# Rework of how the GpSimd engine builds the batch-ownership mask: full-partition selects, then a fold on the Vector engine

A Trainium2 kernel in raw Bass, reviewed for correctness before it was run.

## The reference

~~~python
import numpy as np
import jax
import jax.numpy as jnp
def _softmax(x, axis=-1):
    return jax.nn.softmax(x, axis=axis)
def _gelu(x):
    return jax.nn.gelu(x, approximate=True)
def _silu(x):
    return jax.nn.silu(x)
def _sigmoid(x):
    return jax.nn.sigmoid(x)
def _layernorm(x, axis=-1, eps=1e-05):
    m = jnp.mean(x, axis=axis, keepdims=True)
    v = jnp.var(x, axis=axis, keepdims=True)
    return (x - m) / jnp.sqrt(v + eps)
def _scatter_add(tgt, idx, src, axis=0):
    return tgt.at[idx].add(src)
def _segment_sum(src, seg, n):
    return jax.ops.segment_sum(src, seg, n)
kernel_name = 'mk_cond_resid_d2_seqx_r8_bca9c8'
def setup_inputs(seed: int=0):
    np.random.seed(seed)
    _w = jnp.asarray
    def _rec_inputs():
        import jax
        import jax.numpy as jnp
        _rk = jax.random.key(seed)
        x = -0.000125 + 0.9999 * jax.random.normal(jax.random.fold_in(_rk, 1), (64, 32, 512), jnp.float32)
        _lenS = 32 - jax.random.randint(jax.random.fold_in(_rk, 7), (64,), 0, max(1, 32 // 4) + 1, jnp.int32)
        _lenS2 = 32 - jax.random.randint(jax.random.fold_in(_rk, 8), (64,), 0, max(1, 32 // 4) + 1, jnp.int32)
        itok_B_6_15 = jax.random.randint(jax.random.fold_in(_rk, 11), (64,), 6, 16, jnp.int32)
        itok_B_0_23 = jax.random.randint(jax.random.fold_in(_rk, 12), (64,), 0, 24, jnp.int32)
        return (x, itok_B_6_15, itok_B_0_23)
    x, itok_B_6_15, itok_B_0_23 = _rec_inputs()
    def _L0_cond_setup():
        import jax, jax.numpy as jnp
        import numpy as np
        B, S, D_IN, D_OUT = (4, 256, 512, 512)
        RANK, MAX_LORAS = (16, 32)
        key = jax.random.key(seed)
        ks = jax.random.split(key, 6)
        x = jax.random.normal(ks[0], (B, S, D_IN), dtype=jnp.float32)
        adapter_ids = jax.random.randint(ks[1], (B,), 0, MAX_LORAS)
        base_weight = jax.random.normal(ks[2], (D_OUT, D_IN), dtype=jnp.float32) * D_IN ** (-0.5)
        base_bias = jax.random.normal(ks[3], (D_OUT,), dtype=jnp.float32) * 0.01
        lora_A_w = jax.random.normal(ks[4], (MAX_LORAS, RANK, D_IN), dtype=jnp.float32) * D_IN ** (-0.5)
        lora_B_w = jax.random.normal(ks[5], (MAX_LORAS, D_OUT, RANK), dtype=jnp.float32) * RANK ** (-0.5)
        return {'x': x, 'adapter_ids': adapter_ids, 'base_weight': base_weight, 'base_bias': base_bias, 'lora_A_w': lora_A_w, 'lora_B_w': lora_B_w}
    _L0_cond_all = _L0_cond_setup()
    _L0_cond_in = {k: v for k, v in _L0_cond_all.items() if k in ('base_weight', 'base_bias', 'lora_A_w', 'lora_B_w')}
    del _L0_cond_all
    def _L1_cond_setup():
        import jax, jax.numpy as jnp
        import numpy as np
        R = 16
        ALPHA = 32
        SCALING = ALPHA / R
        SLOTS = 32
        IN_F = 512
        OUT_F = 512
        B, T = (8, 128)
        key = jax.random.key(seed)
        k1, k2, k3, k4, k5, k6 = jax.random.split(key, 6)
        x = jax.random.normal(k1, (B, T, IN_F), dtype=jnp.float32)
        adapter_mapping = jax.random.randint(k2, (B,), 0, SLOTS, dtype=jnp.int32)
        W = jax.random.normal(k3, (OUT_F, IN_F), dtype=jnp.float32) * 0.02
        b = jax.random.normal(k4, (OUT_F,), dtype=jnp.float32) * 0.02
        lora_As = jax.random.normal(k5, (SLOTS, IN_F, R), dtype=jnp.float32) * 0.02
        lora_Bs = jax.random.normal(k6, (SLOTS, R, OUT_F), dtype=jnp.float32) * 0.02
        return {'x': x, 'adapter_mapping': adapter_mapping, 'W': W, 'b': b, 'lora_As': lora_As, 'lora_Bs': lora_Bs}
    _L1_cond_all = _L1_cond_setup()
    _L1_cond_in = {k: v for k, v in _L1_cond_all.items() if k in ('W', 'b', 'lora_As', 'lora_Bs')}
    del _L1_cond_all
    return {'x': x, 'itok_B_6_15': itok_B_6_15, 'itok_B_0_23': itok_B_0_23, 'L0_cond_base_weight': _L0_cond_in['base_weight'], 'L0_cond_base_bias': _L0_cond_in['base_bias'], 'L0_cond_lora_A_w': _L0_cond_in['lora_A_w'], 'L0_cond_lora_B_w': _L0_cond_in['lora_B_w'], 'L1_cond_W': _L1_cond_in['W'], 'L1_cond_b': _L1_cond_in['b'], 'L1_cond_lora_As': _L1_cond_in['lora_As'], 'L1_cond_lora_Bs': _L1_cond_in['lora_Bs']}
def reference(x, itok_B_6_15, itok_B_0_23, L0_cond_base_weight, L0_cond_base_bias, L0_cond_lora_A_w, L0_cond_lora_B_w, L1_cond_W, L1_cond_b, L1_cond_lora_As, L1_cond_lora_Bs):
    import jax
    import jax.numpy as jnp
    def _L0_cond_ref(x, adapter_ids, base_weight, base_bias, lora_A_w, lora_B_w):
        import jax, jax.numpy as jnp
        import numpy as np
        B, S, D_IN, D_OUT = (4, 256, 512, 512)
        RANK, MAX_LORAS = (16, 32)
        result = jnp.einsum('bsd,od->bso', x, base_weight) + base_bias
        A = lora_A_w[adapter_ids]
        Bw = lora_B_w[adapter_ids]
        h = jnp.einsum('bsd,brd->bsr', x, A)
        lora_out = jnp.einsum('bsr,bor->bso', h, Bw)
        result = result + lora_out
        return result.astype(x.dtype)
    def _L1_cond_ref(x, adapter_mapping, W, b, lora_As, lora_Bs):
        import jax, jax.numpy as jnp
        import numpy as np
        R = 16
        ALPHA = 32
        SCALING = ALPHA / R
        SLOTS = 32
        IN_F = 512
        OUT_F = 512
        B, T = (8, 128)
        base_out = jnp.einsum('bti,oi->bto', x, W) + b
        A = lora_As[adapter_mapping]
        Bm = lora_Bs[adapter_mapping]
        lora_h = jnp.einsum('bti,bir->btr', x, A)
        lora_out = jnp.einsum('btr,bro->bto', lora_h, Bm)
        return base_out + lora_out * SCALING
    x = x + _L0_cond_ref(x, itok_B_6_15, L0_cond_base_weight, L0_cond_base_bias, L0_cond_lora_A_w, L0_cond_lora_B_w)
    x = x + _L1_cond_ref(x, itok_B_0_23, L1_cond_W, L1_cond_b, L1_cond_lora_As, L1_cond_lora_Bs)
    return x
_drawn_inputs = setup_inputs
def setup_inputs(seed=0):
    import zlib
    import numpy as np
    out = dict(_drawn_inputs(seed))
    spreads = {}
    factors = {'L0_cond_base_bias': 8.0, 'L1_cond_b': 6.394}
    for name, (base, spread) in spreads.items():
        noise = np.random.default_rng([zlib.crc32(name.encode()), seed]).standard_normal(out[name].shape)
        drawn = base * np.exp(spread * noise) if base else spread * noise
        out[name] = jnp.asarray(drawn.astype(out[name].dtype))
    for name, factor in factors.items():
        out[name] = (out[name] * factor).astype(out[name].dtype)
    return out
~~~

## The kernel before

This version failed with a data race:

~~~text
RaceCondition: Serialization hazard (Pool instruction with Q7 core 4 reading SBUF partitions 64-79 then Pool instruction with Q7 core 0 reading SBUF partitions 64-79): the earlier instruction completes at semaphore $116 >= 32 and engine Pool has only waited for $116 >= 0 when the current instruction issues; two Q7 cores both reading, or both writing, the same 16 SBUF partitions at the same time can corrupt data and hang the Pool engine (seen on trn2 hardware). Make the Pool engine wait for the earlier instruction's completion before it issues the current one.
Earlier instruction:
I-779 :  PL DMACopy out=[dt.float32@b_raw0_set+512:[[4096, 128], [1, 512]]] in=[dt.float32@in_b0_set:[[512, 512], [1, 512]], dt.uint32@b_index_set+1:[[16, 128], [1, 1]], R[Pool_last_index_777]] queue=qPoolDynamic mode=Copy oob_is_err=True cce_op=AluOpType.bypass single_packet=False ant_dge_precooked=False  update:S[b_landed_phase0]+=16
Current instruction:
I-782 :  PL TensorScalarAffineSelect out=[dt.float32@own_batch_set+8192:[[128, 64], [1, 128]]] in=[R[Pool_zero], dt.float32@own_batch_set+8192:[[128, 64], [1, 128]]] base=0 pattern=[[-16, 4], [0, 32]] channel_multiplier=1 compare_op=AluOpType.is_ge fill_value=nan  update:S[mask_steps]++1
~~~

~~~python
from contextlib import ExitStack
import concourse.bass as bass
from concourse import mybir
F32 = mybir.dt.float32
F32R = mybir.dt.float32r
I32 = mybir.dt.int32
U32 = mybir.dt.uint32
ALU = mybir.AluOpType
P = 128
BATCHES, SEQ, FEATURES = 64, 32, 512
ADAPTERS, RANK = 32, 16
TOKENS = BATCHES * SEQ
SLICES = FEATURES // P
CHUNK = 512
CHUNKS = TOKENS // CHUNK
GROUP_BATCHES = P // RANK
GROUP = GROUP_BATCHES * SEQ
GROUPS = CHUNK // GROUP
CHUNK_BATCHES = CHUNK // SEQ
QUADS = 2
QUAD_BATCHES = GROUP_BATCHES // QUADS
QUAD_ROWS = QUAD_BATCHES * RANK
QUAD = QUAD_BATCHES * SEQ
CHUNK_QUADS = GROUPS * QUADS
LAYERS = 2
LORA_SCALE = (1.0, 2.0)
H_STEPS = 4
DMA = 16
HI, LO = 0, 1
PASSES = ((HI, HI), (HI, LO), (LO, HI))
def lora_layers_kernel(nc, xT, ids, ids_by_row, w, bias, lora_a, lora_b, outT):
    with ExitStack() as ctx:
        def sb(name, shape, dt=F32):
            return ctx.enter_context(nc.sbuf_tensor(name, shape, dt))
        def psum(name, shape):
            return ctx.enter_context(nc.psum_tensor(name, shape, F32))
        def sem(name):
            return ctx.enter_context(nc.semaphore(name))
        def pair(make, name, *args):
            return [make(f"{name}{n}", *args) for n in range(2)]
        def parts(name, shape):
            return [[sb(f"{name}{n}_{part}", shape, F32R) for part in ("hi", "lo")] for n in range(2)]
        x = sb("x_all", [P, SLICES, TOKENS])
        x_parts = pair(sb, "x_parts", [P, 2, SLICES, CHUNK], F32R)
        w_raw = pair(sb, "w_raw", [P, SLICES, FEATURES])
        w_parts = parts("w", [P, SLICES, SLICES, P])
        bias_sb = sb("bias_sb", [P, LAYERS * SLICES])
        a_raw = pair(sb, "a_raw", [P, CHUNK_BATCHES, SLICES, RANK])
        a_parts = pair(sb, "a_parts", [P, SLICES, CHUNK_QUADS, 2, QUAD_ROWS], F32R)
        b_raw = pair(sb, "b_raw", [P, CHUNKS * GROUPS, FEATURES])
        b_parts = parts("b", [P, GROUPS, FEATURES])
        h_other = sb("h_other", [P, GROUPS, 2, QUAD])
        h_both = sb("h_both", [P, GROUPS, 2, QUAD])
        h_sum = sb("h_sum", [P, GROUPS, QUAD])
        h_masked = sb("h_masked", [P, GROUPS, QUAD])
        h_parts = [sb(f"h_{part}", [P, GROUPS, GROUP], F32R) for part in ("hi", "lo")]
        own_batch = sb("own_batch", [P, QUAD_BATCHES, SEQ])
        ids_sb = sb("ids_sb", [1, LAYERS * BATCHES], I32)
        ids_row_sb = sb("ids_row_sb", [P, LAYERS * CHUNKS * GROUPS], I32)
        partition = sb("partition", [P, 1], I32)
        rank_row = sb("rank_row", [P, 1], I32)
        rank_row_f = sb("rank_row_f", [P, 1])
        b_index = sb("b_index", [P, LAYERS * CHUNKS * GROUPS], U32)
        out_bank = [psum(f"out_bank{m}", [P, CHUNK]) for m in range(SLICES)]
        h_bank = [psum(f"h_bank{g}", [P, QUADS, 2, QUAD]) for g in range(GROUPS)]
        ids_landed = sem("ids_landed")
        ids_row_landed = sem("ids_row_landed")
        bias_landed = sem("bias_landed")
        w0_landed = [sem(f"w0_landed{k}") for k in range(SLICES)]
        w1_landed = sem("w1_landed")
        x0_landed = [sem(f"x0_landed{k}") for k in range(SLICES)]
        x1_landed = sem("x_chunk1_landed")
        x_rest_landed = sem("x_rest_landed")
        a_landed = pair(sem, "a_landed")
        b_landed = [sem(f"b_landed_phase{q}") for q in range(3)]
        b_rest_landed = sem("b_rest_landed")
        stored = sem("stored")
        index_steps = sem("index_steps")
        mask_steps = sem("mask_steps")
        w_hi = pair(sem, "w_hi")
        w_lo = pair(sem, "w_lo")
        x_hi = pair(sem, "x_hi")
        x_lo = pair(sem, "x_lo")
        a_hi = pair(sem, "a_hi")
        a_lo = pair(sem, "a_lo")
        b_hi = pair(sem, "b_hi")
        b_lo = pair(sem, "b_lo")
        h_moved = sem("h_moved")
        h_steps = sem("h_steps")
        h_hi = sem("h_hi")
        h_lo = sem("h_lo")
        h_zero = sem("h_zero")
        bank_evicted = sem("bank_evicted")
        h_ready = sem("h_ready")
        bank_ready = sem("bank_ready")
        xT_v = xT.rearrange("(p k) t -> p k t", k=SLICES)
        outT_v = outT.rearrange("(p k) t -> p k t", k=SLICES)
        w_v = [v.rearrange("(p k) m q -> p k (m q)", k=SLICES) for v in w]
        def chunk_of(c):
            return bass.ds(c * CHUNK, CHUNK)
        def f32(ap):
            return ap.bitcast(F32)
        def a_part(s, part):
            return a_parts[s][:, :, :, part, :]
        def a_quads(s):
            return a_raw[s][:].rearrange("p b k r -> p k b r")
        def quad_rows(u):
            return slice(u * QUAD_ROWS, (u + 1) * QUAD_ROWS)
        block = ctx.enter_context(nc.Block())
        @block.sync
        def _(sp):
            for k in range(SLICES):
                sp.dma_start(w_raw[0][:, k, :], w_v[0][:, k, :]).then_inc(w0_landed[k], DMA)
                sp.dma_start(x[:, k, 0:CHUNK], xT_v[:, k, 0:CHUNK]).then_inc(x0_landed[k], DMA)
            sp.wait_ge(ids_landed, DMA)
            id_regs = [sp.alloc_register(f"adapter_id{b}") for b in range(CHUNK_BATCHES)]
            def gather_a(s, n, c):
                sp.load(id_regs, ids_sb[0:1, bass.ds(n * BATCHES + c * CHUNK_BATCHES, CHUNK_BATCHES)])
                for b in range(CHUNK_BATCHES):
                    adapter = sp.snap(id_regs[b], min_val=0, max_val=ADAPTERS - 1)
                    sp.dma_start(a_raw[s][:, b, :, :].rearrange("p k r -> p (k r)"),
                                 lora_a[n][bass.ds(adapter, 1)].rearrange("a p e -> (a p) e")
                                 ).then_inc(a_landed[s], DMA)
            gather_a(0, 0, 0)
            gather_a(1, 0, 1)
            with sp.Fori(0, CHUNKS - 2) as j:
                sp.wait_ge(a_lo[0], j + 1)
                gather_a(0, 1, j)
                sp.wait_ge(a_lo[1], j + 1)
                gather_a(1, 0, j + 2)
            sp.wait_ge(a_lo[0], CHUNKS - 1)
            gather_a(0, 1, CHUNKS - 2)
            sp.wait_ge(a_lo[1], CHUNKS - 1)
            gather_a(1, 1, CHUNKS - 1)
        @block.gpsimd
        def _(pool):
            pool.iota(partition[:], pattern=[[0, 1]], base=0, channel_multiplier=1).then_inc(index_steps, 1)
            pool.dma_start(ids_row_sb[:], ids_by_row).then_inc(ids_row_landed, DMA)
            pool.memset(own_batch[:], 1.0).then_inc(mask_steps, 1)
            pool.wait_ge(index_steps, 4)
            def gather_b(n, g, landed):
                col = n * CHUNKS * GROUPS + g
                pool.indirect_dma_start(
                    out=b_raw[n][:, g, :], out_offset=None, in_=lora_b[n],
                    in_offset=bass.IndirectOffsetOnAxis(ap=b_index[:, col:col + 1], axis=0),
                ).then_inc(landed, DMA)
            def load_chunk(c, landed):
                pool.dma_start(x[:, :, c * CHUNK:(c + 1) * CHUNK],
                               xT_v[:, :, c * CHUNK:(c + 1) * CHUNK]).then_inc(landed, DMA)
            for g in range(GROUPS):
                gather_b(0, g, b_landed[0])
            pool.wait_ge(mask_steps, 1)
            for u in range(QUADS):
                rows = own_batch[u * QUAD_ROWS:(u + 1) * QUAD_ROWS]
                pool.affine_select(out=rows, in_=rows, compare_op=ALU.is_ge, fill=0.0, base=0,
                                   pattern=[[-RANK, QUAD_BATCHES], [0, SEQ]],
                                   channel_multiplier=1).then_inc(mask_steps, 1)
            pool.wait_ge(mask_steps, 1 + QUADS)
            for u in range(QUADS):
                rows = own_batch[u * QUAD_ROWS:(u + 1) * QUAD_ROWS]
                pool.affine_select(out=rows, in_=rows, compare_op=ALU.is_ge, fill=0.0, base=RANK - 1,
                                   pattern=[[RANK, QUAD_BATCHES], [0, SEQ]],
                                   channel_multiplier=-1).then_inc(mask_steps, 1)
            pool.wait_ge(a_landed[0], DMA * CHUNK_BATCHES)
            load_chunk(1, x1_landed)
            for g in range(GROUPS, 2 * GROUPS):
                gather_b(0, g, b_landed[1])
            pool.wait_ge(a_landed[1], DMA * CHUNK_BATCHES)
            pool.dma_start(w_raw[1][:], w_v[1]).then_inc(w1_landed, DMA)
            for g in range(GROUPS):
                gather_b(1, g, b_landed[2])
            def low_parts(s, n, c, phases_of_set):
                pool.wait_ge(a_hi[s], phases_of_set + 1)
                pool.tensor_tensor(a_part(s, LO), a_quads(s), f32(a_part(s, HI)), ALU.subtract
                                   ).then_inc(a_lo[s], 1)
                pool.wait_ge(b_hi[s], phases_of_set + 1)
                pool.tensor_tensor(b_parts[s][LO][:], b_raw[n][:, bass.ds(c * GROUPS, GROUPS), :],
                                   f32(b_parts[s][HI][:]), ALU.subtract).then_inc(b_lo[s], 1)
            low_parts(1, 0, 1, 0)
            for c in range(2, CHUNKS):
                load_chunk(c, x_rest_landed)
                for g in range(c * GROUPS, (c + 1) * GROUPS):
                    gather_b(0, g, b_rest_landed)
            for g in range(GROUPS, CHUNKS * GROUPS):
                gather_b(1, g, b_rest_landed)
            with pool.Fori(0, CHUNKS - 2) as j:
                low_parts(0, 1, j, j + 1)
                low_parts(1, 0, j + 2, j + 1)
            low_parts(0, 1, CHUNKS - 2, CHUNKS - 1)
            low_parts(1, 1, CHUNKS - 1, CHUNKS - 1)
        @block.scalar
        def _(act):
            act.dma_start(ids_sb[:], ids).then_inc(ids_landed, DMA)
            act.dma_start(bias_sb[:], bias).then_inc(bias_landed, DMA)
            act.wait_ge(index_steps, 2)
            nc.scalar.copy(rank_row_f[:], rank_row[:]).then_inc(index_steps, 1)
            def x_high(s, c, k):
                nc.scalar.copy(x_parts[s][:, HI, k, :], x[:, k, chunk_of(c)]).then_inc(x_hi[s], 1)
            def a_high(s):
                nc.scalar.copy(a_part(s, HI), a_quads(s)).then_inc(a_hi[s], 1)
            def b_high(s, n, c):
                nc.scalar.copy(b_parts[s][HI][:], b_raw[n][:, bass.ds(c * GROUPS, GROUPS), :]
                               ).then_inc(b_hi[s], 1)
            def prepare(s, n, c, q, phases_of_set):
                act.wait_ge(bank_ready, SLICES * (q - 1))
                for k in range(SLICES):
                    x_high(s, c, k)
                act.wait_ge(a_landed[s], DMA * CHUNK_BATCHES * (phases_of_set + 1))
                a_high(s)
                b_high(s, n, c)
            def h_move(q):
                for g in range(GROUPS):
                    act.wait_ge(h_ready, GROUPS * q + g + 1)
                    for u in range(QUADS):
                        nc.scalar.copy(h_other[quad_rows(u), g, :, :],
                                       h_bank[g][quad_rows(1 - u), u, :, :]).then_inc(h_moved, 1)
            def h_high(q):
                for g in range(GROUPS):
                    act.wait_ge(h_steps, H_STEPS * (GROUPS * q + g + 1))
                    for u in range(QUADS):
                        nc.scalar.copy(h_parts[HI][quad_rows(u), g, u * QUAD:(u + 1) * QUAD],
                                       h_masked[quad_rows(u), g, :]).then_inc(h_hi, 1)
            def store(c, q):
                for m in range(SLICES):
                    act.wait_ge(bank_evicted, SLICES * q + m + 1)
                    act.dma_start(outT_v[:, m, chunk_of(c)], x[:, m, chunk_of(c)]).then_inc(stored, DMA)
            for k in range(SLICES):
                act.wait_ge(x0_landed[k], DMA)
                x_high(0, 0, k)
            act.wait_ge(b_landed[0], DMA * GROUPS)
            b_high(0, 0, 0)
            act.wait_ge(a_landed[0], DMA * CHUNK_BATCHES)
            a_high(0)
            act.wait_ge(x1_landed, DMA)
            for k in range(SLICES):
                x_high(1, 1, k)
            h_move(0)
            h_high(0)
            act.wait_ge(a_landed[1], DMA * CHUNK_BATCHES)
            a_high(1)
            act.wait_ge(b_landed[1], DMA * GROUPS)
            b_high(1, 0, 1)
            act.wait_ge(w1_landed, DMA)
            for k in range(SLICES):
                nc.scalar.copy(w_parts[1][HI][:, k, :, :], w_raw[1][:, k, :]).then_inc(w_hi[1], 1)
            act.wait_ge(b_landed[2], DMA * GROUPS)
            def prepare_l1(j):
                act.wait_ge(bank_evicted, SLICES * (2 * j + 1))
                prepare(0, 1, j, 2 * j + 2, j + 1)
            prepare_l1(0)
            h_move(1)
            h_high(1)
            act.wait_ge(x_rest_landed, DMA * (CHUNKS - 2))
            act.wait_ge(b_rest_landed, DMA * GROUPS * (LAYERS * CHUNKS - 3))
            with act.Fori(0, CHUNKS - 2) as j:
                prepare(1, 0, j + 2, 2 * j + 3, j + 1)
                h_move(2 * j + 2)
                h_high(2 * j + 2)
                store(j, 2 * j + 2)
                prepare_l1(j + 1)
                h_move(2 * j + 3)
                h_high(2 * j + 3)
            act.wait_ge(bank_evicted, SLICES * (2 * CHUNKS - 2))
            prepare(1, 1, CHUNKS - 1, 2 * CHUNKS - 1, CHUNKS - 1)
            h_move(2 * CHUNKS - 2)
            h_high(2 * CHUNKS - 2)
            store(CHUNKS - 2, 2 * CHUNKS - 2)
            h_move(2 * CHUNKS - 1)
            h_high(2 * CHUNKS - 1)
            store(CHUNKS - 1, 2 * CHUNKS - 1)
            act.wait_ge(stored, DMA * SLICES * CHUNKS)
        @block.vector
        def _(dve):
            for part in (HI, LO):
                dve.memset(f32(h_parts[part][:]), 0.0).then_inc(h_zero, 1)
            dve.wait_ge(index_steps, 1)
            dve.tensor_scalar(rank_row[:], partition[:], RANK - 1, None, ALU.bitwise_and
                              ).then_inc(index_steps, 1)
            dve.wait_ge(index_steps, 3)
            dve.wait_ge(ids_row_landed, DMA)
            dve.tensor_scalar(b_index[:], ids_row_sb[:], float(RANK), rank_row_f[:, 0:1], ALU.mult, ALU.add
                              ).then_inc(index_steps, 1)
            def w_low(n, k):
                dve.wait_ge(w_hi[n], k + 1)
                dve.tensor_tensor(w_parts[n][LO][:, k, :, :].rearrange("p m q -> p (m q)"),
                                  w_raw[n][:, k, :],
                                  f32(w_parts[n][HI][:, k, :, :]).rearrange("p m q -> p (m q)"),
                                  ALU.subtract).then_inc(w_lo[n], 1)
            def x_low(s, c, phases_of_set):
                for k in range(SLICES):
                    dve.wait_ge(x_hi[s], SLICES * phases_of_set + k + 1)
                    dve.tensor_tensor(x_parts[s][:, LO, k, :], x[:, k, chunk_of(c)],
                                      f32(x_parts[s][:, HI, k, :]), ALU.subtract).then_inc(x_lo[s], 1)
            def mask_and_low(n, q):
                for g in range(GROUPS):
                    before = H_STEPS * (GROUPS * q + g)
                    for u in range(QUADS):
                        dve.wait_ge(h_moved, QUADS * (GROUPS * q + g) + u + 1)
                        dve.tensor_tensor(h_both[quad_rows(u), g, :, :], h_bank[g][quad_rows(u), u, :, :],
                                          h_other[quad_rows(u), g, :, :], ALU.add).then_inc(h_steps, 1)
                    dve.wait_ge(h_steps, before + 2)
                    dve.tensor_tensor(h_sum[:, g, :], h_both[:, g, HI, :], h_both[:, g, LO, :], ALU.add
                                      ).then_inc(h_steps, 1)
                    dve.wait_ge(h_steps, before + 3)
                    dve.scalar_tensor_tensor(
                        out=h_masked[:, g, :], in0=h_sum[:, g, :], scalar=LORA_SCALE[n],
                        in1=own_batch[:].rearrange("p b s -> p (b s)"), op0=ALU.mult, op1=ALU.mult,
                    ).then_inc(h_steps, 1)
                for g in range(GROUPS):
                    for u in range(QUADS):
                        dve.wait_ge(h_hi, QUADS * (GROUPS * q + g) + u + 1)
                        block_of = (quad_rows(u), g, slice(u * QUAD, (u + 1) * QUAD))
                        dve.tensor_tensor(h_parts[LO][block_of], h_masked[quad_rows(u), g, :],
                                          f32(h_parts[HI][block_of]), ALU.subtract).then_inc(h_lo, 1)
            def evict(n, c, q):
                for m in range(SLICES):
                    dve.wait_ge(bank_ready, SLICES * q + m + 1)
                    col = n * SLICES + m
                    dve.scalar_tensor_tensor(
                        out=x[:, m, chunk_of(c)], in0=out_bank[m][:], scalar=bias_sb[:, col:col + 1],
                        in1=x[:, m, chunk_of(c)], op0=ALU.add, op1=ALU.add).then_inc(bank_evicted, 1)
            for k in range(SLICES):
                dve.wait_ge(w0_landed[k], DMA)
                dve.tensor_copy(w_parts[0][HI][:, k, :, :].rearrange("p m q -> p (m q)"), w_raw[0][:, k, :]
                                ).then_inc(w_hi[0], 1)
                w_low(0, k)
                dve.wait_ge(x_hi[0], k + 1)
                dve.tensor_tensor(x_parts[0][:, LO, k, :], x[:, k, 0:CHUNK],
                                  f32(x_parts[0][:, HI, k, :]), ALU.subtract).then_inc(x_lo[0], 1)
            dve.wait_ge(b_hi[0], 1)
            dve.tensor_tensor(b_parts[0][LO][:], b_raw[0][:, 0:GROUPS, :], f32(b_parts[0][HI][:]),
                              ALU.subtract).then_inc(b_lo[0], 1)
            dve.wait_ge(a_hi[0], 1)
            dve.tensor_tensor(a_part(0, LO), a_quads(0), f32(a_part(0, HI)), ALU.subtract
                              ).then_inc(a_lo[0], 1)
            dve.wait_ge(mask_steps, 1 + 2 * QUADS)
            dve.wait_ge(bias_landed, DMA)
            x_low(1, 1, 0)
            mask_and_low(0, 0)
            evict(0, 0, 0)
            for k in range(SLICES):
                w_low(1, k)
            x_low(0, 0, 1)
            mask_and_low(0, 1)
            evict(0, 1, 1)
            with dve.Fori(0, CHUNKS - 2) as j:
                x_low(1, j + 2, j + 1)
                mask_and_low(1, 2 * j + 2)
                evict(1, j, 2 * j + 2)
                x_low(0, j + 1, j + 2)
                mask_and_low(0, 2 * j + 3)
                evict(0, j + 2, 2 * j + 3)
            x_low(1, CHUNKS - 1, CHUNKS - 1)
            mask_and_low(1, 2 * CHUNKS - 2)
            evict(1, CHUNKS - 2, 2 * CHUNKS - 2)
            mask_and_low(1, 2 * CHUNKS - 1)
            evict(1, CHUNKS - 1, 2 * CHUNKS - 1)
        @block.tensor
        def _(pe):
            def base(s, n, m, k, part_of_w, part_of_x, first):
                return nc.tensor.matmul(out_bank[m][:], w_parts[n][part_of_w][:, k, m, :],
                                        x_parts[s][:, part_of_x, k, :], start=first, stop=False)
            def lora_down(s, g):
                for u in range(QUADS):
                    quad = g * QUADS + u
                    for k in range(SLICES):
                        last = nc.tensor.matmul(
                            h_bank[g][:, u, :, :], a_parts[s][:, k, quad, :, :].rearrange("p a c -> p (a c)"),
                            x_parts[s][:, :, k, quad * QUAD:(quad + 1) * QUAD],
                            start=(k == 0), stop=(k == SLICES - 1))
                last.then_inc(h_ready, 1)
            def lora_up(s, m, g):
                for i, (part_of_b, part_of_h) in enumerate(PASSES):
                    last = nc.tensor.matmul(
                        out_bank[m][:, g * GROUP:(g + 1) * GROUP],
                        b_parts[s][part_of_b][:, g, m * P:(m + 1) * P], h_parts[part_of_h][:, g, :],
                        start=False, stop=(g == GROUPS - 1 and i == len(PASSES) - 1))
                return last
            def finish_bank(s, m):
                for g in range(GROUPS):
                    last = lora_up(s, m, g)
                last.then_inc(bank_ready, 1)
            def phase(s, n, q, phases_of_set):
                pe.wait_ge(x_lo[s], SLICES * (phases_of_set + 1))
                pe.wait_ge(a_lo[s], phases_of_set + 1)
                pe.wait_ge(h_steps, H_STEPS * GROUPS * q)
                for g in range(GROUPS):
                    lora_down(s, g)
                for m in range(SLICES):
                    pe.wait_ge(bank_evicted, SLICES * (q - 1) + m + 1)
                    for k in range(SLICES):
                        for i, (part_of_w, part_of_x) in enumerate(PASSES):
                            base(s, n, m, k, part_of_w, part_of_x, k == 0 and i == 0)
                    if m == 1:
                        pe.wait_ge(b_lo[s], phases_of_set + 1)
                        pe.wait_ge(h_lo, QUADS * GROUPS * (q + 1))
                        finish_bank(s, 0)
                    if m >= 1:
                        finish_bank(s, m)
            for k in range(SLICES):
                pe.wait_ge(w_hi[0], k + 1)
                pe.wait_ge(x_hi[0], k + 1)
                for m in range(SLICES):
                    base(0, 0, m, k, HI, HI, k == 0)
                pe.wait_ge(w_lo[0], k + 1)
                if k < SLICES - 1:
                    for m in range(SLICES):
                        base(0, 0, m, k, LO, HI, False)
                pe.wait_ge(x_lo[0], k + 1)
                for m in range(SLICES):
                    base(0, 0, m, k, HI, LO, False)
            pe.wait_ge(a_lo[0], 1)
            for g in range(GROUPS):
                lora_down(0, g)
            for m in range(SLICES):
                base(0, 0, m, SLICES - 1, LO, HI, False)
            pe.wait_ge(b_lo[0], 1)
            for g in range(GROUPS):
                pe.wait_ge(h_lo, QUADS * (g + 1))
                for m in range(SLICES):
                    last = lora_up(0, m, g)
                    if g == GROUPS - 1:
                        last.then_inc(bank_ready, 1)
            with pe.Fori(0, CHUNKS - 1) as j:
                phase(1, 0, 2 * j + 1, j)
                pe.wait_ge(w_lo[1], SLICES)
                phase(0, 1, 2 * j + 2, j + 1)
            phase(1, 1, 2 * CHUNKS - 1, CHUNKS - 1)
def kernel(x, itok_B_6_15, itok_B_0_23, L0_cond_base_weight, L0_cond_base_bias, L0_cond_lora_A_w,
           L0_cond_lora_B_w, L1_cond_W, L1_cond_b, L1_cond_lora_As, L1_cond_lora_Bs):
    import numpy as np
    import concourse.bacc as bacc
    from concourse.bass_utils import run_bass_kernel_spmd
    def arr(a):
        return np.ascontiguousarray(np.asarray(a))
    def feature_slices(a):
        a = np.asarray(a)
        return arr(a.reshape(a.shape[:-1] + (P, SLICES)).swapaxes(-1, -2))
    ids = np.stack([np.asarray(itok_B_6_15), np.asarray(itok_B_0_23)])
    by_row = np.repeat(ids.reshape(LAYERS, CHUNKS * GROUPS, GROUP_BATCHES).transpose(2, 0, 1), RANK, axis=0)
    ins = {
        "in_xT": arr(np.asarray(x).reshape(TOKENS, FEATURES).T),
        "in_ids": arr(ids.reshape(1, LAYERS * BATCHES)),
        "in_ids_by_row": arr(by_row.reshape(P, LAYERS * CHUNKS * GROUPS)),
        "in_w0": feature_slices(np.asarray(L0_cond_base_weight).T),
        "in_w1": feature_slices(np.asarray(L1_cond_W).T),
        "in_bias": arr(np.concatenate([np.asarray(L0_cond_base_bias).reshape(P, SLICES),
                                       np.asarray(L1_cond_b).reshape(P, SLICES)], axis=1)),
        "in_a0": arr(np.asarray(L0_cond_lora_A_w).transpose(0, 2, 1)).reshape(ADAPTERS, P, SLICES * RANK),
        "in_a1": arr(L1_cond_lora_As).reshape(ADAPTERS, P, SLICES * RANK),
        "in_b0": feature_slices(np.asarray(L0_cond_lora_B_w).transpose(0, 2, 1)).reshape(
            ADAPTERS * RANK, FEATURES),
        "in_b1": feature_slices(L1_cond_lora_Bs).reshape(ADAPTERS * RANK, FEATURES),
    }
    nc = bacc.Bacc("TRN2", target_bir_lowering=False, num_devices=1)
    t = {name: nc.dram_tensor(name, a.shape, mybir.dt.from_np(a.dtype), kind="ExternalInput").ap()
         for name, a in ins.items()}
    out = nc.dram_tensor("out_yT", (FEATURES, TOKENS), F32, kind="ExternalOutput").ap()
    lora_layers_kernel(nc, t["in_xT"], t["in_ids"], t["in_ids_by_row"], (t["in_w0"], t["in_w1"]),
                       t["in_bias"], (t["in_a0"], t["in_a1"]), (t["in_b0"], t["in_b1"]), out)
    r = run_bass_kernel_spmd(nc, [ins], core_ids=[0])
    return arr(r.results[0]["out_yT"].T).reshape(BATCHES, SEQ, FEATURES)
~~~

## The change

The mask marks, for each LoRA row, which batch of its quad the row belongs to. The earlier build ran `affine_select` on partition halves, which put a different Q7 core on partitions 64-79 than the preceding gather. This version builds an eight-batch mask `own_in_group` over all 128 partitions, so each Q7 core stays on its own partitions. The Vector engine then adds the mask's two halves into the four-batch `own_batch` that the rest of the kernel already uses.

~~~diff
--- before.py
+++ after.py
@@ -53,8 +53,9 @@
         h_both = sb("h_both", [P, GROUPS, 2, QUAD])
         h_sum = sb("h_sum", [P, GROUPS, QUAD])
         h_masked = sb("h_masked", [P, GROUPS, QUAD])
         h_parts = [sb(f"h_{part}", [P, GROUPS, GROUP], F32R) for part in ("hi", "lo")]
+        own_in_group = sb("own_in_group", [P, GROUP_BATCHES, SEQ])
         own_batch = sb("own_batch", [P, QUAD_BATCHES, SEQ])
         ids_sb = sb("ids_sb", [1, LAYERS * BATCHES], I32)
         ids_row_sb = sb("ids_row_sb", [P, LAYERS * CHUNKS * GROUPS], I32)
         partition = sb("partition", [P, 1], I32)
@@ -135,9 +136,9 @@
         @block.gpsimd
         def _(pool):
             pool.iota(partition[:], pattern=[[0, 1]], base=0, channel_multiplier=1).then_inc(index_steps, 1)
             pool.dma_start(ids_row_sb[:], ids_by_row).then_inc(ids_row_landed, DMA)
-            pool.memset(own_batch[:], 1.0).then_inc(mask_steps, 1)
+            pool.memset(own_in_group[:], 1.0).then_inc(mask_steps, 1)
             pool.wait_ge(index_steps, 4)
             def gather_b(n, g, landed):
                 col = n * CHUNKS * GROUPS + g
                 pool.indirect_dma_start(
@@ -149,19 +150,15 @@
                                xT_v[:, :, c * CHUNK:(c + 1) * CHUNK]).then_inc(landed, DMA)
             for g in range(GROUPS):
                 gather_b(0, g, b_landed[0])
             pool.wait_ge(mask_steps, 1)
-            for u in range(QUADS):
-                rows = own_batch[u * QUAD_ROWS:(u + 1) * QUAD_ROWS]
-                pool.affine_select(out=rows, in_=rows, compare_op=ALU.is_ge, fill=0.0, base=0,
-                                   pattern=[[-RANK, QUAD_BATCHES], [0, SEQ]],
-                                   channel_multiplier=1).then_inc(mask_steps, 1)
-            pool.wait_ge(mask_steps, 1 + QUADS)
-            for u in range(QUADS):
-                rows = own_batch[u * QUAD_ROWS:(u + 1) * QUAD_ROWS]
-                pool.affine_select(out=rows, in_=rows, compare_op=ALU.is_ge, fill=0.0, base=RANK - 1,
-                                   pattern=[[RANK, QUAD_BATCHES], [0, SEQ]],
-                                   channel_multiplier=-1).then_inc(mask_steps, 1)
+            pool.affine_select(out=own_in_group[:], in_=own_in_group[:], compare_op=ALU.is_ge, fill=0.0,
+                               base=0, pattern=[[-RANK, GROUP_BATCHES], [0, SEQ]],
+                               channel_multiplier=1).then_inc(mask_steps, 1)
+            pool.wait_ge(mask_steps, 2)
+            pool.affine_select(out=own_in_group[:], in_=own_in_group[:], compare_op=ALU.is_ge, fill=0.0,
+                               base=RANK - 1, pattern=[[RANK, GROUP_BATCHES], [0, SEQ]],
+                               channel_multiplier=-1).then_inc(mask_steps, 1)
             pool.wait_ge(a_landed[0], DMA * CHUNK_BATCHES)
             load_chunk(1, x1_landed)
             for g in range(GROUPS, 2 * GROUPS):
                 gather_b(0, g, b_landed[1])
@@ -332,9 +329,12 @@
                               ALU.subtract).then_inc(b_lo[0], 1)
             dve.wait_ge(a_hi[0], 1)
             dve.tensor_tensor(a_part(0, LO), a_quads(0), f32(a_part(0, HI)), ALU.subtract
                               ).then_inc(a_lo[0], 1)
-            dve.wait_ge(mask_steps, 1 + 2 * QUADS)
+            dve.wait_ge(mask_steps, 3)
+            dve.tensor_tensor(own_batch[:], own_in_group[:, 0:QUAD_BATCHES, :],
+                              own_in_group[:, QUAD_BATCHES:, :], ALU.add).then_inc(mask_steps, 1)
+            dve.wait_ge(mask_steps, 4)
             dve.wait_ge(bias_landed, DMA)
             x_low(1, 1, 0)
             mask_and_low(0, 0)
             evict(0, 0, 0)
~~~

## The check

The check is the build for the chip, then a run in the instruction-level simulator with its race detector on. The run must end, and the outputs must be finite and agree with the reference within bounds. The ways it can end:

A. it passes
B. a data race: two accesses to the same memory (SBUF, PSUM or DRAM) that nothing orders, a PSUM bank conflict among them
C. a semaphore race: a wait that different increments can meet, or an increment or clear that is not ordered with a wait and can change what the wait sees
D. deadlock or hang: instructions wait on each other for ever, whether the build finds the cycle, the simulator stops, or the run times out
E. NaN or inf turns up in an output or on the way
F. wrong values: finite, but they differ from the reference by more than the check allows
G. a read of memory that was never written or still holds another tile's data, or an access out of bounds
H. the build refuses the kernel: no space, an operand or instruction that the hardware rules do not allow, or a check of the builder such as low-precision accumulation
I. the chip stops the program with an error

## The review, before the run

**The reported hazard.** Every Pool compute instruction now starts at partition 0 and spans 128 partitions: `iota`, `memset`, both `affine_select` calls and the `tensor_tensor` calls in `low_parts`. Core k therefore always serves partitions 16k to 16k+15. The gather's read of `b_index` and the select's read of `own_in_group` use the same core per partition, so that hazard is closed.

**Mask values.** The first select keeps `p - 16b >= 0` and the second keeps `15 - p + 16b >= 0`, so `own_in_group[p, b]` is 1 exactly when b = p//16. Adding columns 0-3 to columns 4-7 gives 1 where (p//16) mod 4 equals the quad-local batch. That is the old mask.

**`mask_steps`.** `memset` gives 1, the selects give 2 and 3, and the DVE add gives 4. Pool waits for 1 and 2; DVE waits for 3 and then 4 before `own_batch` is read. Each value has a single ordered producer. No cycle arises, because Pool reaches the selects after `index_steps` 4, which DVE reaches earlier.

**Space.** `own_in_group` adds 1 KiB per partition. The total is about 196 KiB of roughly 208 KiB. PSUM uses six banks: four `out_bank` and two `h_bank`.

**DMA counts.**
- `b_rest_landed`: 4 + 6 gathers make 160, and the wait is 16·2·5 = 160.
- `stored`: 16 stores make 256, as waited.
- `a_landed` is waited for at full multiples of 256.

**Reuse.**
- `x_parts`, `a_parts` and `b_parts` are rewritten only after `bank_ready` for phase q-2, directly or through `a_hi`/`b_hi`.
- `h_parts` is rewritten after phase q-1 is ready. For q=7 this comes through `store(CHUNKS - 2, ...)`.
- `h_bank` is rewritten after `pe.wait_ge(h_steps, H_STEPS * GROUPS * q)`, which also covers the ACT copies.
- `out_bank[m]` is guarded by `bank_evicted` and `bank_ready`.

**PSUM flags.** The second quad's start in an `h_bank` clears bits only after the first quad's sum is finished. `lora_up` adds onto columns that the base matmuls have already written.

**`h_zero`.** Nothing waits on it. The zero blocks reach PE through later DVE increments, which relies on DVE finishing in order. This is plausible, but it is a small risk.

**Shapes.** `a_quads` is [128,4,16,16] against `a_part` [128,4,4,64]. The element order agrees and the previous version built, so little risk is left.

**Least trusted place: `h_move` against `mask_and_low`.** The earlier run stopped at the mask, before this code could execute. ACT copies `h_bank[g][quad_rows(1 - u), u, :, :]` for u=0 and then u=1 with no wait between them. Its u=0 copy reads partitions 64-127 and its u=1 copy reads partitions 0-63.

DVE adds `h_bank[g][quad_rows(u), u, :, :]` after `dve.wait_ge(h_moved, QUADS * (GROUPS * q + g) + u + 1)`. For q=0, g=0, u=0 that wait is `h_moved >= 1`, which the first ACT copy alone meets. DVE then reads partitions 0-63 of `h_bank[0]` while ACT's second copy reads partitions 0-63 of the same bank.

The columns differ (u=0 against u=1), but the bank and the quadrants 0 and 1 are the same. ACT does not wait for DVE before its u=1 copy, and DVE does not wait for `h_moved >= 2` before its u=0 add. Nothing orders the two. The ACT copy is 256 columns long and is issued right behind the first, so the overlap is likely in time as well as in principle.

The Trainium skill's "PSUM — Partial Sum Buffer" page says that a ScalarE access and a VectorE access to one bank and 32-partition quadrant collide even when both are reads of disjoint columns. The pattern repeats for both groups and all eight phases. DVE's u=1 add is safe, since ACT has finished that bank by then.

The doubt left is whether the detector flags read against read in PSUM. It already reports a read-read hazard between Q7 cores, so it probably does.

Chances: A 0.22, B 0.66, C 0.02, D 0.03, E 0.01, F 0.03, G 0.01, H 0.01, I 0.01

Forecast: B

## The result

The version failed with a data race.

~~~text
PsumBankConflict: PSUM bank conflict (core 0): DVE READ(h_bank0) and the earlier Activation READ(h_bank0) both use PSUM bank 4, partitions 0-31, and nothing orders them: the earlier instruction is Activation instruction #15 and engine DVE is only synchronized with Activation instructions through #14. Two engines may not access one 2048-byte PSUM bank within the same 32-partition quadrant at the same time, reads included and whether or not their bytes overlap (here partitions 0-63 on Activation and 0-63 on DVE): the bank is one single-ported RAM per partition and the hardware does not arbitrate. On trn2 the NEFF runs to completion and NRT reports TRAINIUM_NC_ERROR_TYPE_PSUM_COLLISION (NRT_EXEC_COMPLETED_WITH_ERR, code 1004), a colliding read can return corrupted data and a colliding Activation or DVE write is mostly dropped; measured for every pairing of a PE write, an Activation read or write and a DVE read or write in one block, clean across quadrants and across banks. Order the two with a semaphore wait, or put them on different banks. (neuron-cc's scheduler fences such pairs, in a pass concourse does not run; Tile serializes the accesses to each PSUM bank.)
Prior Instruction I-902 : ACT TensorCopy out=[dt.float32@h_other_set+32768:[[512, 64], [1, 256]]] in=[dt.float32@h_bank0_set+256:[[512, 64], [1, 256]]]  update:S[h_moved]++1
Current Instruction I-1239 : DVE TensorTensor wait:S[h_moved]>=1 out=[dt.float32@h_both_set:[[512, 64], [1, 256]]] in=[dt.float32@h_bank0_set:[[512, 64], [1, 256]], dt.float32@h_other_set:[[512, 64], [1, 256]]] op=AluOpType.add  update:S[h_steps]++1
~~~

## The repair

A later version passed the same check. Against the failing version:

~~~diff
--- before.py
+++ after.py
@@ -291,8 +291,8 @@
             def mask_and_low(n, q):
                 for g in range(GROUPS):
                     before = H_STEPS * (GROUPS * q + g)
+                    dve.wait_ge(h_moved, QUADS * (GROUPS * q + g + 1))
                     for u in range(QUADS):
-                        dve.wait_ge(h_moved, QUADS * (GROUPS * q + g) + u + 1)
                         dve.tensor_tensor(h_both[quad_rows(u), g, :, :], h_bank[g][quad_rows(u), u, :, :],
                                           h_other[quad_rows(u), g, :, :], ALU.add).then_inc(h_steps, 1)
                     dve.wait_ge(h_steps, before + 2)
~~~

## Why

**The fault.** ScalarE and VectorE can read one PSUM bank at the same time, because VectorE's wait covers only the first of the two ScalarE copies out of that bank.

With QUAD = 128, `h_bank[g]` has shape [128, 2, 2, 128]. That is 512 fp32 per partition, one full bank. In `h_move`, ScalarE issues two copies per group with no wait between them, reading `h_bank[g][quad_rows(1 - u), u, :, :]`. For u = 0 it reads partitions 64-127, columns 0-255. For u = 1 it reads partitions 0-63, columns 256-511. Each copy adds one to `h_moved`.

In `mask_and_low`, VectorE reads `h_bank[g][quad_rows(u), u, :, :]` behind this line:

`dve.wait_ge(h_moved, QUADS * (GROUPS * q + g) + u + 1)`

For q = 0, g = 0, u = 0 the threshold is 1. The first ScalarE copy meets it alone. VectorE may then read partitions 0-63, columns 0-255, while ScalarE's second copy reads partitions 0-63, columns 256-511. Columns, and so bytes, are disjoint, but the bank and quadrants 0 and 1 are shared.

**The message.** It shows exactly this pair. The Activation instruction reads `h_bank0_set+256` over 64 partitions, which is column 256, so u = 1. It writes `h_other_set+32768`; a row of `h_other` is 512 elements, so that is partition 64, again u = 1. The DVE instruction carries `wait:S[h_moved]>=1` and reads `h_bank0_set` from offset 0, so u = 0. The detector says DVE is synchronized only through Activation instruction #14, while the conflicting copy is #15.

The u = 1 add was already safe: its threshold of 2 means both copies of that group have completed.

**The mask rework.** It did not create this fault. `h_move` and the pair of waits in `mask_and_low` are the same in the version before, whose run stopped at the Pool hazard first. The new run reports no Pool hazard before this conflict. The later passing version leaves `own_in_group` and the fold untouched.

**The repair.** One line does the work:

`dve.wait_ge(h_moved, QUADS * (GROUPS * q + g + 1))`

It stands before the `u` loop. For q = 0, g = 0 the threshold is 2, so both ScalarE copies out of `h_bank[0]` have completed before either VectorE add reads it. ScalarE's next copies go to `h_bank[1]`, a different bank. It returns to `h_bank[0]` only after `h_ready` of the next phase, and the matmuls that raise that count follow `pe.wait_ge(h_steps, H_STEPS * GROUPS * q)`, which covers VectorE's adds.

Dropping the wait inside the `u` loop is only tidying, because the new threshold implies both old ones. The repair is a cure: it adds the missing order and silences nothing. VectorE loses the chance to overlap its first add with the second copy; no timing is shown.

**Not settled.** The report names one pair in one bank. That the other group and the later phases had the same gap follows from the formula, but the run stopped at the first report. The message shows a missing order; it does not show that a wrong value was read.

## On a chip

Yes, where the two reads overlap in time: the Trainium skill's "PSUM — Partial Sum Buffer" page reports that ScalarE-read against VectorE-read on one bank and quadrant raised `PSUM_COLLISION` on 20 of 20 executes, disjoint columns included, with colliding readers mostly getting wrong data. The tool message describes the same collision, reads included: the run completes with code 1004, and a colliding read can return corrupted data. How often this kernel's two reads would meet on a chip was not run.

## The review in hindsight

The review named the cause and chose the right letter. The deciding step was to put numbers into the wait: "For q=0, g=0, u=0 that wait is `h_moved >= 1`, which the first ACT copy alone meets." It then compared accesses by bank and quadrant and not by bytes: "The columns differ (u=0 against u=1), but the bank and the quadrants 0 and 1 are the same." The tool names the same two instructions, the same partitions and the same threshold.

Two further steps helped. It cleared the changed mask code by working out values and counts, and then moved on to code that the earlier failure had kept from being tested. It also separated the unsafe u = 0 add from the safe u = 1 add, which agrees with the repair's choice of threshold.

The doubt it kept, whether read against read in PSUM is flagged, is answered by the message: "reads included". No real flaw shows.

## What to carry to other kernels

When two engines share a PSUM bank, check order by bank and 32-partition quadrant, and count reads against reads; disjoint columns give no protection. Where one engine issues several accesses to a bank in a row, the other engine's wait must cover the last of them that shares a quadrant, not just the one that produced its data, unless the later accesses in turn wait for that engine. When a change clears a failure, review unchanged code behind the old stopping point too, since the earlier run never vouched for it.
